# A change to a kernel

A Trainium2 kernel in raw Bass. Each change is traced through the code before it is run; then its result is given, and at the end why.

## The inputs

From the reference program:

~~~python
kernel_name = 'mk_flamingo_gated_d1_seqx_r8_4bc8f0'
~~~

The reference program's inputs, by name, type and shape:

~~~text
x: float32 [32, 64, 512]
ctx_4096: float32 [32, 64, 512]
g_xattn: float32 [1]
g_ffn: float32 [1]
L0_xattn_Wq: float32 [512, 64]
L0_xattn_Wk: float32 [512, 64]
L0_xattn_Wv: float32 [512, 64]
L0_xattn_Wo: float32 [64, 512]
L0_xattn_bo: float32 [64]
L0_xattn_g: float32 [1, 64, 1]
L0_ffn_gate_qweight: int32 [64, 1376]
L0_ffn_gate_scales: float16 [4, 1376]
L0_ffn_gate_zeros: int32 [4, 172]
L0_ffn_up_qweight: int32 [64, 1376]
L0_ffn_up_scales: float16 [4, 1376]
L0_ffn_up_zeros: int32 [4, 172]
L0_ffn_down_qweight: int32 [172, 512]
L0_ffn_down_scales: float16 [11, 512]
L0_ffn_down_zeros: int32 [11, 64]
~~~

## The kernel

This version passes the check below. Parts that the changes do not touch are left out, as marked.

~~~python
from contextlib import ExitStack
import concourse.bass as bass
from concourse import mybir
F32, F32R, BF16, F16, I32 = (mybir.dt.float32, mybir.dt.float32r, mybir.dt.bfloat16, mybir.dt.float16,
                             mybir.dt.int32)
ALU = mybir.AluOpType
ACT = mybir.ActivationFunctionType
AX = mybir.AxisListType
P = 128
BATCH, C, N = 32, 64, 512
HEADS, DH = 8, 64
O = HEADS * DH
OT = O // P
NT = N // P
PAIRS = BATCH // 2
EPS = 1e-5
INTER, GROUP, PACK = 1376, 128, 8
# ... lines 18 to 20 left out
CHUNK = 512
# ... lines 22 to 30 left out
def moments(pool, stats, work, inv_counts, half_eps, minus_half, step, before):
    count = [0]
    def tt(out, a, b, op):
        ins = pool.tensor_tensor(out, a, b, op)
        count[0] += 1
        if count[0] <= 7:
            ins.then_inc(step, 1)
            pool.wait_ge(step, before + count[0])
        return ins
    tt(work[..., 2:4], stats[..., 1:3], stats[..., 4:6], ALU.add)
    tt(work[..., 0:2], work[..., 2:4], inv_counts, ALU.mult)
    tt(work[..., 4:5], stats[..., 1:2], stats[..., 4:5], ALU.subtract)
    tt(work[..., 5:6], work[..., 4:5], half_eps[..., 0:1], ALU.mult)
    tt(work[..., 4:5], work[..., 5:6], work[..., 5:6], ALU.mult)
    tt(work[..., 5:6], work[..., 4:5], work[..., 1:2], ALU.add)
    tt(work[..., 6:7], work[..., 5:6], half_eps[..., 1:2], ALU.add)
    return tt(work[..., 7:8], work[..., 6:7], minus_half, ALU.pow)
def attention(nc, x, ctx, g_xattn, wq, wk, wv, wo, bo, g, matrices, xall, stats2, ident, w_gu, d_int):
    with ExitStack() as st:
# ... lines 50 to 53 left out
        ekT = sb("ekT", [P, 2, NT, O])
# ... lines 55 to 57 left out
        wqT_hi, wqT_lo = sb("wqT_hi", [P, O], F32R), sb("wqT_lo", [P, O], F32R)
        wkT_hi, wkT_lo = sb("wkT_hi", [P, O], F32R), sb("wkT_lo", [P, O], F32R)
# ... lines 60 to 63 left out
        head_sum = sb("head_sum", [P, 2, 32])
        batch_sum = sb("batch_sum", [P, 32])
        minus_half = sb("minus_half", [P, 8])
        ones = sb("ones", [P, 8])
        inv_counts, half_eps = sb("inv_counts", [P, 2]), sb("half_eps", [P, 2])
        bo_col, gate_col, g_col, tanh_col = (sb(n, [P, 1]) for n in ("bo_col", "gate_col", "g_col", "tanh_col"))
        ctx_raw = sb("ctx_raw", [P, 2, N])
        xn = sb("xn", [P, N])
        xs = sb("xs", [P, 2, 2, N], F32R)
        cs = sb("cs", [P, 2, N], F32R)
        stats = sb("stats", [P, 6])
        ln_work = sb("ln_work", [P, 8])
        qmax = sb("qmax", [P, NT, 2, HEADS])
        qmax_rows = sb("qmax_rows", [P, N], F32R)
        kneg = sb("kneg", [P, 2 * OT])
        ksum = sb("ksum", [P, 2 * OT])
        kinv = sb("kinv", [P, 2, 2 * OT])
        ek = sb("ek", [P, 2, OT, N])
        eq = sb("eq", [P, 2, 2, OT, N])
        ctxT = sb("ctxT", [P, NT, P])
        den = sb("den", [P, N])
        den_sq = sb("den_sq", [P, C])
        rden = sb("rden", [P, C])
        rden_parts = sb("rden_parts", [P, 2, C], F32R)
        rden_rows = sb("rden_rows", [P, N], F32R)
        kctxT = sb("kctxT", [P, O])
        fold = sb("fold", [P, 2 * OT, C])
        y0 = sb("y0", [P, N])
        ysq = sb("ysq", [P, N])
        ss_rows = sb("ss_rows", [32, N])
        ss_sq = sb("ss_sq", [P, 8])
        ss_max = sb("ss_max", [P, 8])
# ... lines 96 to 106 left out
        bank = [st.enter_context(nc.psum_tensor(f"bank{i}", [P, 512], F32)) for i in range(8)]
        dve_ring = bank[0:2]
        k_ring = bank[2:4]
        act_ring = bank[4:6]
        small = bank[6:8]
# ... lines 112 to 115 left out
        rden_step, norm_step, ss_bounded, bn2_done, yn_ready, rn_mm = (
            sem(n) for n in ("rden_step", "norm_step", "ss_bounded", "bn2_done", "yn_ready", "rn_mm"))
        loaded = [sem("loaded_even"), sem("loaded_odd")]
        ln_stats, pool_step, rstd_ready, xn_ready = (
            sem(n) for n in ("ln_stats", "pool_step", "rstd_ready", "xn_ready"))
        x_hi, x_lo, c_hi, c_lo = (sem(n) for n in ("x_hi", "x_lo", "c_hi", "c_lo"))
        t_mm, k_mm, q_mm, kt_mm, b_mm = (sem(n) for n in ("t_mm", "k_mm", "q_mm", "kt_mm", "b_mm"))
        t_max, k_max, k_exp, kt_evac, q_exp, q_norm = (
            sem(n) for n in ("t_max", "k_max", "k_exp", "kt_evac", "q_exp", "q_norm"))
        d_mm, a_mm, m_mm, qmaxT_mm, ct_mm, f_mm, ss_mm = (
            sem(n) for n in ("d_mm", "a_mm", "m_mm", "qmaxT_mm", "ct_mm", "f_mm", "ss_mm"))
        d_evac, a_evac, m_evac, qmaxT_evac, ct_evac, y_evac, ss_evac = (
            sem(n) for n in ("d_evac", "a_evac", "m_evac", "qmaxT_evac", "ct_evac", "y_evac", "ss_evac"))
        kinv_ready, rden_ready, rn_ready, x1_done = (
            sem(n) for n in ("kinv_ready", "rden_ready", "rn_ready", "x1_done"))
        den_spread, rden_gathered, ss_spread, rn_gathered = (
            sem(n) for n in ("den_spread", "rden_gathered", "ss_spread", "rn_gathered"))
# ... lines 133 to 144 left out
        def _(sp):
            def load(p, half, par):
                sp.dma_start(xall[:, p, :], x_rows[p]).then_inc(loaded[par], 16)
                sp.dma_start(ctx_raw[:, par, :], ctx_rows[p]).then_inc(loaded[par], 16)
            def row(ap):
                return ap.rearrange("(c one) -> c one", one=1)
            for w, dst in ((wq, wq_sb), (wk, wk_sb), (wv, wv_sb)):
                for twice in range(2):
                    sp.dma_start(dst[:, :, twice, :], w.rearrange("(t p) c -> p t c", p=P)).then_inc(weights_in, 16)
            sp.dma_start(wo_sb[:, :], wo).then_inc(weights_in, 16)
            load(0, 0, 0)
            load(1, 0, 1)
            for b in range(2):
                half = slice(b * C, (b + 1) * C)
                sp.dma_start(bo_col[half, :], row(bo)).then_inc(weights_in, 16)
# ... lines 160 to 165 stand in the diff
                    sp.dma_start(ss_sq[:, :],
                                 ss_rows[0:2, :].rearrange("b (k m) -> b k m", m=8)).then_inc(ss_spread, 16)
                    sp.wait_ge(rn_ready, 2 * r2 + 2)
# ... lines 169 to 186 stand in the diff
                rows = width(k) if kind == 2 and isinstance(k, int) else P
                if not (isinstance(p, int) and p == 2):
                    sp.wait_ge(w_int, p - 2)
                sp.dma_start(zero_packed[:, 0:count * cols // PACK],
                             zeros[bass.ds(k, count), :].rearrange("g w -> (g w)").partition_broadcast(P)
                             ).then_inc(zeros_in, 16)
                for c in range(count):
                    words = qweight[bass.ds((k + c) * (GROUP // PACK), rows // PACK), :]
                    sp.dma_start(packed[0:rows, c * cols:(c + 1) * cols],
                                 words.unsqueeze(1).to_broadcast([rows // PACK, PACK, cols])).then_inc(packed_in, 16)
            def step_and_load(p, i, par, project, combine, residual, weights=None):
# ... lines 198 to 217 left out
        def _(pool):
# ... lines 219 to 241 left out
            rows = head_of_row[:, :, :].rearrange("r bt (e d) -> r bt e d", e=2)
            for part in range(2):
                then(pool.affine_select(out=rows, in_=rows, compare_op=ALU.not_equal, fill=1.0, base=-16 * part,
                                        pattern=[[-2, 2 * OT], [-1, 2], [0, DH]], channel_multiplier=1))
            rows = batch_of_row[:, :].rearrange("r (b c) -> r b c", b=2)
            for part in range(2):
                then(pool.affine_select(out=rows, in_=rows, compare_op=ALU.not_equal, fill=1.0, base=-2 * part,
                                        pattern=[[-1, 2], [0, C]], channel_multiplier=1))
            for e in range(2):
                half = slice(e * DH, (e + 1) * DH)
                for tt in range(2):
                    then(pool.memset(head_sum[half, tt, :].rearrange("o (m f) -> o m f", f=4)[:, :, 2 * tt + e],
                                     float(DH) ** 0.5))
                then(pool.memset(batch_sum[half, :].rearrange("o (m f) -> o m f", f=2)[:, :, e], 1.0))
# ... lines 256 to 262 stand in the diff
                pool.wait_ge(norm_step, r + 1)
                pool.tensor_tensor(rn_parts[:, 0, :], rn_sq[:, :], ones[:, :], ALU.mult).then_inc(rn_ready, 1)
# ... lines 265 to 280 stand in the diff
        def _(act):
            act.wait_ge(weights_T, 1)
            act.activation(wqT_hi[:, :], bank[0][:, :], ACT.Copy).then_inc(wT_hi_ready, 1)
            act.wait_ge(weights_T, 2)
            act.activation(wkT_hi[:, :], bank[1][:, :], ACT.Copy, scale=-1.0).then_inc(wT_hi_ready, 1)
            act.wait_ge(weights_T, 3)
            act.activation(woT[:, :, :].rearrange("p t c -> p (t c)"), bank[2][:, 0:OT * C], ACT.Copy).then_inc(wT_ready, 1)
            act.wait_ge(consts_made, CONSTS_MADE)
            act.activation(spread[:, :, :], head_of_row[:, :, :], ACT.Copy).then_inc(wT_ready, 1)
            act.activation(spread_batch[:, :], batch_of_row[:, :], ACT.Copy).then_inc(wT_ready, 1)
            act.activation(minus_spread[:, :, :], head_of_row[:, :, :], ACT.Copy, scale=-1.0).then_inc(wT_ready, 1)
            act.wait_ge(fold_mm, 1)
            for b in range(2):
                rows = slice(b * C, (b + 1) * C)
                for e in range(2):
                    act.activation(foldT[rows, b, e::2, :], bank[3 + e][rows, :].rearrange("c (h d) -> c h d", d=C)[:, e::2, :],
                                   ACT.Copy).then_inc(fold_ready, 1)
            act.wait_ge(weights_in, 16 * WEIGHT_DMAS)
            act.activation(tanh_col[:, :], tanh_col[:, :], ACT.Tanh).then_inc(gate_parts, 1)
            def ctx_high(p, half, par):
                act.wait_ge(loaded[par], 32 * (half + 1))
                for b in range(2):
                    rows = slice(b * C, (b + 1) * C)
                    act.activation(cs[rows, b, :], ctx_raw[rows, par, :], ACT.Copy).then_inc(c_hi, 1)
            def x_high(p, par):
                act.wait_ge(xn_ready, p + 1)
                for b in range(2):
                    rows = slice(b * C, (b + 1) * C)
                    act.activation(xs[rows, par, b, :], xn[rows, :], ACT.Copy).then_inc(x_hi, 1)
            ctx_high(0, 0, 0)
# ... lines 311 to 362 stand in the diff
                step(2 * i, i, 0, True, True, True)
                step(2 * i + 1, i, 1, True, True, True)
# ... lines 365 to 370 stand in the diff
            pe.wait_ge(weights_in, 16 * WEIGHT_DMAS)
            for w, ps in ((wq_sb, bank[0]), (wk_sb, bank[1])):
                for t in range(OT):
                    last = pe.transpose(ps[:, t * P:(t + 1) * P], w[:, t, :, :].rearrange("p a c -> p (a c)"), ident[:, :])
                last.then_inc(weights_T, 1)
            for t in range(OT):
                last = pe.transpose(bank[2][:, t * C:(t + 1) * C], wo_sb[:, t * P:(t + 1) * P], ident[0:C, 0:C])
            last.then_inc(weights_T, 1)
            pe.wait_ge(wT_ready, 1)
            for h in range(HEADS):
                rows = slice((h % 2) * DH, (h % 2 + 1) * DH)
                last = pe.matmul(bank[3 + h % 2][:, h * C:(h + 1) * C], wv_sb[rows, h // 2, :, :].rearrange("p a c -> p (a c)"),
                                 woT[rows, h // 2, :], start=True, stop=True)
            last.then_inc(fold_mm, 1)
            pe.wait_ge(wT_ready, 4)
            pe.wait_ge(wT_lo_ready, 2)
            pe.wait_ge(fold_ready, 4)
            def step(p, i, par, project, combine, residual):
# ... lines 389 to 439 stand in the diff
                                            qmax[:, t, :, :].rearrange("n b h -> n (b h)"), ident[:, :])
                    last.then_inc(qmaxT_mm, 1)
                def act_ring_free(kind, b, t):
                    if t >= 2:
                        pe.wait_ge(kt_evac if kind == "kt" else q_exp, 8 * p + 4 * b + t - 1)
                    elif kind == "q":
                        pe.wait_ge(kt_evac, 8 * p + 4 * b + t + 3)
                    elif b == 1:
                        pe.wait_ge(q_exp, 8 * p + t + 3)
                    elif not first:
                        pe.wait_ge(q_exp, 8 * p - 1 + t)
                def k_transposed(b, t):
                    act_ring_free("kt", b, t)
                    if t == 0:
                        pe.wait_ge(k_exp, 8 * p + 4 * b + 4)
                    for ot in range(OT):
                        last = pe.transpose(act_ring[t % 2][:, ot * P:(ot + 1) * P], ek[:, b, ot, t * P:(t + 1) * P], ident[:, :])
                    last.then_inc(kt_mm, 1)
                def q_logits(b, t):
                    act_ring_free("q", b, t)
                    if b == 0 and t == 0:
                        pe.wait_ge(qmaxT_evac, p + 1)
                    out, cols = act_ring[t % 2][:, :], slice(t * P, (t + 1) * P)
                    pe.matmul(out, wqT_hi[:, cols], xs[:, par, b, :], start=True, stop=False)
                    pe.matmul(out, wqT_lo[:, cols], xs[:, par, b, :], start=False, stop=False)
                    pe.matmul(out, minus_spread[:, k_slot(b, t), :], qmax_rows[:, :], start=False,
                              stop=True).then_inc(q_mm, 1)
                def fold_context():
                    pe.wait_ge(a_evac, r + 1)
                    for b in range(2):
                        for t in range(OT):
                            for e in range(2):
                                last = pe.matmul(small[1][e * DH:(e + 1) * DH, k_slot(b, t) * C:(k_slot(b, t) + 1) * C],
                                                 kctxT[:, t * P + e * DH:t * P + (e + 1) * DH],
                                                 foldT[:, b, 2 * t + e, :], start=True, stop=True)
                    last.then_inc(m_mm, 1)
                def spread_reciprocals(b, t):
# ... lines 477 to 487 stand in the diff
                              start=True, stop=True).then_inc(b_mm, 1)
                def ctx_transposed():
                    pe.wait_ge(loaded[par], 32 * (i + 1))
                    pe.wait_ge(qmaxT_evac, p + 1)
                    for t in range(NT):
                        last = pe.transpose(small[0][:, t * P:(t + 1) * P], ctx_raw[:, par, t * P:(t + 1) * P], ident[:, :])
                    last.then_inc(ct_mm, 1)
                def spread_inverse_norm():
                    pe.wait_ge(rn_gathered, 32 * (r - 1) + 32)
                    if combine:
                        pe.wait_ge(m_evac, r + 1)
# ... lines 499 to 554 stand in the diff
                step(2 * i, i, 0, True, True, True)
                step(2 * i + 1, i, 1, True, True, True)
            step(PAIRS, PAIRS // 2, 0, False, True, True)
            step(PAIRS + 1, PAIRS // 2, 1, False, False, True)
        @block.vector
        def _(dve):
            for n, (ps, hi, lo, sign) in enumerate(((bank[0], wqT_hi, wqT_lo, 1.0), (bank[1], wkT_hi, wkT_lo, -1.0))):
                dve.wait_ge(wT_hi_ready, n + 1)
                dve.scalar_tensor_tensor(out=lo[:, :], in0=ps[:, :], scalar=sign, in1=hi[:, :].bitcast(F32), op0=ALU.mult,
                                         op1=ALU.subtract).then_inc(wT_lo_ready, 1)
            dve.wait_ge(gate_parts, 1)
            dve.tensor_scalar(gate_col[:, :], g_col[:, :], tanh_col[:, 0:1], float(C) ** 0.5, ALU.mult,
                              ALU.mult).then_inc(gate_parts, 1)
# ... lines 568 to 570 left out
            def unpack(p, kind, k, count):
                cols = count * matrices[kind][0].shape[1]
                rows = width(k) if kind == 2 and isinstance(k, int) else P
# ... lines 574 to 576 left out
                for e in range(PACK):
                    last = dve.tensor_scalar(zero[:, 0:cols].rearrange("p (w e) -> p w e", e=PACK)[:, :, e],
# ... lines 579 to 589 left out
                    word, z = (a.rearrange("p (g n) -> p g n", g=count) for a in (word, z))
                else:
                    out = w_gu[:, kind, bass.ds(k, 1), :]
                    word, z = word.unsqueeze(1), z.unsqueeze(1)
                dve.scalar_tensor_tensor(out=out, in0=word, scalar=1.0, in1=z, op0=ALU.subtract,
                                         op1=ALU.subtract).then_inc(w_int, 1)
            def layernorm_stats(p, half, par):
                masks_made(dve)
                dve.wait_ge(loaded[par], 32 * (half + 1))
                if not (isinstance(p, int) and p == 0):
                    dve.wait_ge(rstd_ready, p)
# ... lines 601 to 649 stand in the diff
                    dve.wait_ge(rden_step, 2 * r + 1)
                    if residual:
                        dve.wait_ge(rden_gathered, 32 * r)
                    dve.tensor_copy(rden_parts[:, 0, :], rden[:, :]).then_inc(rden_step, 1)
# ... lines 654 to 670 stand in the diff
                    dve.tensor_tensor(yn[:, :], y0[:, :], small[1][:, :], ALU.mult).then_inc(yn_ready, 1)
# ... lines 672 to 688 stand in the diff
                step(2 * i, i, 0, True, True, True)
                unpack(2 * i, 0, i - 1, 1)
                step(2 * i + 1, i, 1, True, True, True)
                unpack(2 * i + 1, 1, i - 1, 1)
            with dve.Fori(GH + 1, PAIRS // 2 - 1) as i:
                step(2 * i, i, 0, True, True, True)
                unpack(2 * i, 2, DOWNS * i - DOWNS * (GH + 1), 2)
                step(2 * i + 1, i, 1, True, True, True)
                unpack(2 * i + 1, 2, DOWNS * i - DOWNS * (GH + 1) + 2, 2)
            step(PAIRS - 2, PAIRS // 2 - 1, 0, True, True, True)
            unpack(PAIRS - 2, 2, IT - 3, 2)
# ... lines 700 to 705 left out
def feed_forward(nc, xall, stats2, ident, w_gu, d_int, g_ffn, gate_scales, up_scales, down_scales, out):
    with ExitStack() as st:
# ... lines 708 to 711 left out
        minus_half = sb("minus_half2", [P, PAIRS])
# ... lines 713 to 716 left out
        ln_work = sb("ln_work2", [P, PAIRS, 8])
        rstd = sb("rstd2", [P, PAIRS])
        inv_counts, half_eps = sb("inv_counts2", [P, PAIRS, 2]), sb("half_eps2", [P, PAIRS, 2])
        xn = sb("xn2", [P, 2, N])
# ... lines 721 to 729 left out
        bank = [st.enter_context(nc.psum_tensor(f"ffn_bank{i}", [P, 512], F32)) for i in range(8)]
# ... lines 731 to 735 left out
        rstd_step, xn_ready, xT_mm, xT_hi_ready, xT_lo_ready = (
# ... lines 737 to 748 left out
        def projected(j, it, first=None):
# ... lines 750 to 763 left out
        def _(pool):
# ... lines 765 to 772 left out
            def low_part(j, it, first):
                n, w = IT * j + it, width(it)
                pool.wait_ge(in_hi_ready, n + 1)
                if not (first and it < 2):
                    pool.wait_ge(down_mm, projected(*two_units_back(j, it, first)))
                pool.tensor_tensor(in_lo[0:w, it % 3, :], inter[0:w, :], in_hi[0:w, it % 3, :].bitcast(F32),
                                   ALU.subtract).then_inc(in_lo_ready, 1)
# ... lines 780 to 985 left out
def build(nc, x, ctx, g_xattn, g_ffn, wq, wk, wv, wo, bo, g, gate_q, gate_s, gate_z, up_q, up_s, up_z, down_q, down_s,
          down_z, out):
    with ExitStack() as st:
        xall = st.enter_context(nc.sbuf_tensor("xall", [P, PAIRS, N], F32))
        stats2 = st.enter_context(nc.sbuf_tensor("stats2", [P, PAIRS, 6], F32))
        ident = st.enter_context(nc.sbuf_tensor("ident", [P, P], F32))
# ... lines 992 to 1009 left out
~~~

## The check

Each version is built for the chip and then run in the instruction-level simulator with its race detector on. The run must end, and the outputs must be finite and agree with the reference within bounds. A version can fail by a data race, a semaphore race, a deadlock, NaN or inf, wrong values, a read of memory that it has not written, or a refusal by the build. The simulator fills memory that was never written with NaN and refuses most reads of bytes that still belong to an earlier tile.

## Change 1, to the kernel above

~~~diff
--- before.py
+++ after.py
@@ -160,6 +160,17 @@
                 sp.dma_start(g_col[half, :], g.rearrange("one c two -> (one c) two")).then_inc(weights_in, 16)
             sp.dma_start(tanh_col[:, :], row(g_xattn).to_broadcast([P, 1])).then_inc(weights_in, 16)
             def step(p, i, par, project, combine, residual):
+                if combine:
+                    r = p - 1
+                    sp.wait_ge(d_evac, r + 1)
+                    for grp in range(4):
+                        sp.dma_start(den_sq[32 * grp:32 * grp + 32, :],
+                                     den[32 * grp:32 * grp + 4, :].rearrange("h (k m) -> h k m", m=C)
+                                     ).then_inc(den_spread, 16)
+                    sp.wait_ge(rden_ready, r + 1)
+                    for part in range(2):
+                        sp.dma_start(rden_rows[16 * part:16 * part + 16, :].bitcast(F32).rearrange("r (k m) -> r k m", m=C),
+                                     rden_parts[:, part, :].bitcast(F32)).then_inc(rden_gathered, 16)
                 if residual:
                     r2 = p - 2
                     sp.wait_ge(ss_evac, r2 + 1)
@@ -169,18 +180,6 @@
                     for part in range(2):
                         sp.dma_start(rn_rows[2 * part:2 * part + 2, :].bitcast(F32).rearrange("b (k m) -> b k m", m=8),
                                      rn_parts[:, part, :].bitcast(F32)).then_inc(rn_gathered, 16)
-                if combine:
-                    r = p - 1
-                    sp.wait_ge(d_evac, r + 1)
-                    for grp in range(4):
-                        sp.dma_start(den_sq[32 * grp:32 * grp + 32, :],
-                                     den[32 * grp:32 * grp + 4, :].rearrange("h (k m) -> h k m", m=C)
-                                     ).then_inc(den_spread, 16)
-                if combine:
-                    sp.wait_ge(rden_ready, r + 1)
-                    for part in range(2):
-                        sp.dma_start(rden_rows[16 * part:16 * part + 16, :].bitcast(F32).rearrange("r (k m) -> r k m", m=C),
-                                     rden_parts[:, part, :].bitcast(F32)).then_inc(rden_gathered, 16)
             def load_weights(p, kind, k, count):
                 qweight, _, zeros = matrices[kind]
                 cols = qweight.shape[1]
@@ -256,7 +255,9 @@
             assert made[0] == CONSTS_MADE
             def layernorm(p):
                 pool.wait_ge(ln_stats, p + 1)
-                moments(pool, stats[:, :], ln_work[:, :], inv_counts[:, :], half_eps[:, :], minus_half[:, 0:1], pool_step, 7 * p).then_inc(rstd_ready, 1)
+                moments(pool, stats[:, :], ln_work[:, :], inv_counts[:, :], half_eps[:, :], minus_half[:, 0:1], pool_step,
+                        7 * p).then_inc(rstd_ready, 1)
+                pool.wait_ge(rstd_ready, p + 1)
             def inverse_norm(r):
                 pool.wait_ge(ss_bounded, r + 1)
                 pool.tensor_tensor(rn_sq[:, :], ss_max[:, :], minus_half[:, :], ALU.pow).then_inc(norm_step, 1)
@@ -265,16 +266,34 @@
                 pool.wait_ge(rn_ready, 2 * r + 1)
                 pool.tensor_tensor(rn_parts[:, 1, :], rn_sq[:, :], rn_parts[:, 0, :].bitcast(F32),
                                    ALU.subtract).then_inc(rn_ready, 1)
+                pool.wait_ge(rn_ready, 2 * r + 2)
+            def low_parts(p, hi_ready, raw, split, lo_ready):
+                for b in range(2):
+                    rows, other = slice(b * C, (b + 1) * C), slice((1 - b) * C, (2 - b) * C)
+                    pool.wait_ge(hi_ready, 2 * p + b + 1)
+                    pool.tensor_tensor(split[other, b, :], raw[rows], split[rows, b, :].bitcast(F32),
+                                       ALU.subtract).then_inc(lo_ready, 1)
+                    pool.wait_ge(lo_ready, 2 * p + b + 1)
+            def step(p, par, residual, following=True):
+                if following:
+                    layernorm(p + 1)
+                    low_parts(p + 1, c_hi, ctx_raw[:, 1 - par, :], cs, c_lo)
+                if residual:
+                    inverse_norm(p - 2)
+                if following:
+                    low_parts(p + 1, x_hi, xn[:, :], xs[:, 1 - par], x_lo)
             pool.wait_ge(consts_made, made[0])
             layernorm(0)
-            layernorm(1)
-            layernorm(2)
-            with pool.Fori(2, PAIRS - 1) as p:
-                inverse_norm(p - 2)
-                layernorm(p + 1)
-            inverse_norm(PAIRS - 3)
-            inverse_norm(PAIRS - 2)
-            inverse_norm(PAIRS - 1)
+            low_parts(0, c_hi, ctx_raw[:, 0, :], cs, c_lo)
+            low_parts(0, x_hi, xn[:, :], xs[:, 0], x_lo)
+            step(0, 0, False)
+            step(1, 1, False)
+            with pool.Fori(1, PAIRS // 2 - 1) as i:
+                step(2 * i, 0, True)
+                step(2 * i + 1, 1, True)
+            step(PAIRS - 2, 0, True)
+            for p in range(PAIRS - 1, PAIRS + 2):
+                step(p, p % 2, True, False)
         def k_slot(b, t):
             return b * OT + t
         @block.scalar
@@ -311,52 +330,66 @@
             x_high(0, 0)
             def step(p, i, par, project, combine, residual, last=False):
                 r = p - 1
-                def k_exps(b):
+                first = isinstance(p, int) and p == 0
+                def k_exp_tile(b, t):
+                    n = 8 * p + b * OT + t
+                    act.wait_ge(k_max, n + 1)
+                    if t == 0 and not first:
+                        act.wait_ge(kt_mm, 8 * p - 4 + 4 * b)
+                        if b == 0:
+                            act.wait_ge(kinv_ready, p)
+                    act.activation(ek[:, b, t, :], k_ring[t % 2][:, :], ACT.Exp, bias=kneg[:, k_slot(b, t):k_slot(b, t) + 1],
+                                   scale=-1.0, accum_out=ksum[:, k_slot(b, t):k_slot(b, t) + 1]).then_inc(k_exp, 1)
+                def k_transposed(b, t):
+                    act.wait_ge(kt_mm, 8 * p + 4 * b + t + 1)
+                    act.activation(ekT[:, b, t, :], act_ring[t % 2][:, :], ACT.Copy).then_inc(kt_evac, 1)
+                def q_exp_tile(b, t):
+                    act.wait_ge(q_mm, 8 * p + 4 * b + t + 1)
+                    act.activation(eq[:, par, b, t, :], act_ring[t % 2][:, :], ACT.Exp).then_inc(q_exp, 1)
+                if project:
                     for t in range(OT):
-                        n = 8 * p + b * OT + t
-                        act.wait_ge(k_max, n + 1)
-                        if t == 0 and not first:
-                            act.wait_ge(kt_mm, 8 * p - 4 + 4 * b)
-                            if b == 0:
-                                act.wait_ge(kinv_ready, p)
-                        act.activation(ek[:, b, t, :], k_ring[t % 2][:, :], ACT.Exp, bias=kneg[:, k_slot(b, t):k_slot(b, t) + 1],
-                                       scale=-1.0, accum_out=ksum[:, k_slot(b, t):k_slot(b, t) + 1]).then_inc(k_exp, 1)
-                first = isinstance(p, int) and p == 0
-                if project:
-                    k_exps(0)
+                        k_exp_tile(0, t)
                 if combine:
                     act.wait_ge(d_mm, r + 1)
                     act.activation(den[:, :], small[0][:, :], ACT.Copy).then_inc(d_evac, 1)
                 if project:
-                    k_exps(1)
+                    for t in range(OT - 1):
+                        k_exp_tile(1, t)
+                if residual:
+                    act.wait_ge(f_mm, r)
+                    act.activation(y0[:, :], small[1][:, :], ACT.Identity, bias=bo_col[:, 0:1]).then_inc(y_evac, 1)
+                    act.activation(ysq[:, :], small[1][:, :], ACT.Square, bias=bo_col[:, 0:1]).then_inc(y_evac, 1)
+                if project:
+                    k_exp_tile(1, OT - 1)
+                    k_transposed(0, 0)
+                    k_transposed(0, 1)
+                if residual:
+                    act.wait_ge(ss_mm, r)
+                    act.activation(ss_rows[:, :], small[0][0:32, :], ACT.Copy).then_inc(ss_evac, 1)
+                if project:
+                    k_transposed(0, 2)
+                    act.wait_ge(qmaxT_mm, p + 1)
+                    act.activation(qmax_rows[0:16, :], small[0][0:16, :], ACT.Copy).then_inc(qmaxT_evac, 1)
                 if combine:
                     act.wait_ge(a_mm, r + 1)
                     act.activation(kctxT[:, :], small[1][:, :], ACT.Copy).then_inc(a_evac, 1)
                 if project:
-                    act.wait_ge(qmaxT_mm, p + 1)
-                    act.activation(qmax_rows[0:16, :], small[0][0:16, :], ACT.Copy).then_inc(qmaxT_evac, 1)
+                    k_transposed(0, 3)
                     if not last:
                         act.wait_ge(k_mm, 8 * p + 8)
                         ctx_high(p + 1, i + par, 1 - par)
-                    for b in range(2):
-                        for t in range(NT):
-                            act.wait_ge(kt_mm, 8 * p + 4 * b + t + 1)
-                            act.activation(ekT[:, b, t, :], act_ring[t % 2][:, :], ACT.Copy).then_inc(kt_evac, 1)
-                        if b == 1 and not last:
-                            x_high(p + 1, 1 - par)
-                        for t in range(OT):
-                            act.wait_ge(q_mm, 8 * p + 4 * b + t + 1)
-                            act.activation(eq[:, par, b, t, :], act_ring[t % 2][:, :], ACT.Exp).then_inc(q_exp, 1)
+                    for t in range(OT):
+                        q_exp_tile(0, t)
+                    for t in range(NT):
+                        k_transposed(1, t)
+                    if not last:
+                        x_high(p + 1, 1 - par)
+                    for t in range(OT):
+                        q_exp_tile(1, t)
                     act.wait_ge(ct_mm, p + 1)
                     act.activation(ctxT[:, :, :].rearrange("n t c -> n (t c)"), small[0][:, :], ACT.Copy).then_inc(ct_evac, 1)
-                if combine:
-                    act.wait_ge(f_mm, r + 1)
-                    if residual:
-                        act.wait_ge(yn_ready, r)
-                    act.activation(y0[:, :], small[1][:, :], ACT.Identity, bias=bo_col[:, 0:1]).then_inc(y_evac, 1)
-                    act.activation(ysq[:, :], small[1][:, :], ACT.Square, bias=bo_col[:, 0:1]).then_inc(y_evac, 1)
-                    act.wait_ge(ss_mm, r + 1)
-                    act.activation(ss_rows[:, :], small[0][0:32, :], ACT.Copy).then_inc(ss_evac, 1)
+                if residual:
+                    act.wait_ge(yn_ready, r)
             step(0, 0, 0, True, False, False)
             step(1, 0, 1, True, True, False)
             with act.Fori(1, PAIRS // 2 - 1) as i:
@@ -365,6 +398,7 @@
             step(PAIRS - 2, PAIRS // 2 - 1, 0, True, True, True)
             step(PAIRS - 1, PAIRS // 2 - 1, 1, True, True, True, last=True)
             step(PAIRS, PAIRS // 2, 0, False, True, True)
+            step(PAIRS + 1, PAIRS // 2, 1, False, False, True)
         @block.tensor
         def _(pe):
             pe.wait_ge(consts_made, CONSTS_MADE)
@@ -389,51 +423,50 @@
                 r = p - 1
                 first = isinstance(p, int) and p == 0
                 qpar = 1 - par
-                def t_and_k(b):
-                    for t in range(4):
-                        n = 8 * p + 4 * b + t
-                        if b == 0 and t < 2:
-                            if combine:
-                                if residual:
-                                    pe.wait_ge(q_norm, 8 * r - 1 + t)
-                        else:
-                            pe.wait_ge(t_max, n - 1)
-                        if t == 0:
-                            pe.wait_ge(x_lo, 2 * p + b + 1)
-                        pe.matmul(dve_ring[t % 2][:, :], xs[:, par, b, t * P:(t + 1) * P], wqT_hi[:, :],
-                                  start=True, stop=True).then_inc(t_mm, 1)
-                        if not (first and b == 0 and t < 2):
-                            pe.wait_ge(k_exp, n - 1)
-                        if t == 0:
-                            pe.wait_ge(c_lo, 2 * p + b + 1)
-                        pe.matmul(k_ring[t % 2][:, :], wkT_hi[:, t * P:(t + 1) * P], cs[:, b, :], start=True, stop=False)
-                        pe.matmul(k_ring[t % 2][:, :], wkT_lo[:, t * P:(t + 1) * P], cs[:, b, :],
-                                  start=False, stop=True).then_inc(k_mm, 1)
-                def denominators():
-                    pe.wait_ge(q_exp, 8 * r + 8)
+                def t_and_k(b, t):
+                    n = 8 * p + 4 * b + t
+                    if b == 0 and t < 2:
+                        if residual:
+                            pe.wait_ge(q_norm, 8 * r - 1 + t)
+                    else:
+                        pe.wait_ge(t_max, n - 1)
+                    if t == 0:
+                        pe.wait_ge(x_lo, 2 * p + b + 1)
+                    pe.matmul(dve_ring[t % 2][:, :], xs[:, par, b, t * P:(t + 1) * P], wqT_hi[:, :],
+                              start=True, stop=True).then_inc(t_mm, 1)
+                    if not (first and b == 0 and t < 2):
+                        pe.wait_ge(k_exp, n - 1)
+                    if t == 0:
+                        pe.wait_ge(c_lo, 2 * p + b + 1)
+                    pe.matmul(k_ring[t % 2][:, :], wkT_hi[:, t * P:(t + 1) * P], cs[:, b, :], start=True, stop=False)
+                    pe.matmul(k_ring[t % 2][:, :], wkT_lo[:, t * P:(t + 1) * P], cs[:, b, :],
+                              start=False, stop=True).then_inc(k_mm, 1)
+                def denominators(tt):
+                    if tt == 0:
+                        pe.wait_ge(q_exp, 8 * r + 8)
+                        pe.wait_ge(ct_evac, r + 1)
+                    for grp in range(4):
+                        b, t = grp // 2, 2 * (grp % 2) + tt
+                        last = pe.matmul(small[0][32 * grp:32 * grp + 32, :], head_sum[:, tt, :], eq[:, qpar, b, t, :],
+                                         start=(tt == 0), stop=(tt == 1))
+                    if tt == 1:
+                        last.then_inc(d_mm, 1)
+                def context(t):
+                    if t == 0:
+                        pe.wait_ge(kt_evac, 8 * r + 8)
+                        pe.wait_ge(ct_evac, r + 1)
+                        if residual:
+                            pe.wait_ge(y_evac, 2 * r)
+                    for b in range(2):
+                        last = pe.matmul(small[1][b * C:(b + 1) * C, :], ctxT[:, t, b * C:(b + 1) * C], ekT[:, b, t, :],
+                                         start=(t == 0), stop=(t == NT - 1))
+                    if t == NT - 1:
+                        last.then_inc(a_mm, 1)
+                def q_max_rows():
+                    pe.wait_ge(t_max, 8 * p + 8)
                     if residual:
                         pe.wait_ge(ss_evac, r)
-                    else:
-                        pe.wait_ge(ct_evac, r + 1)
-                    for tt in range(2):
-                        for grp in range(4):
-                            b, t = grp // 2, 2 * (grp % 2) + tt
-                            last = pe.matmul(small[0][32 * grp:32 * grp + 32, :], head_sum[:, tt, :], eq[:, qpar, b, t, :],
-                                             start=(tt == 0), stop=(tt == 1))
-                    last.then_inc(d_mm, 1)
-                def context():
-                    pe.wait_ge(kt_evac, 8 * r + 8)
-                    pe.wait_ge(ct_evac, r + 1)
-                    if residual:
-                        pe.wait_ge(y_evac, 2 * r)
-                    for t in range(NT):
-                        for b in range(2):
-                            last = pe.matmul(small[1][b * C:(b + 1) * C, :], ctxT[:, t, b * C:(b + 1) * C], ekT[:, b, t, :],
-                                             start=(t == 0), stop=(t == NT - 1))
-                    last.then_inc(a_mm, 1)
-                def q_max_rows():
-                    pe.wait_ge(t_max, 8 * p + 8)
-                    if combine:
+                    elif combine:
                         pe.wait_ge(d_evac, r + 1)
                     for t in range(NT):
                         last = pe.transpose(small[0][0:16, t * P:(t + 1) * P],
@@ -477,11 +510,8 @@
                     n = 8 * r + 4 * b + t
                     if b == 0 and t == 0:
                         pe.wait_ge(rden_gathered, 32 * (r + 1))
-                    if b == 0 and t < 2:
-                        if project:
-                            pe.wait_ge(t_max, 8 * p + 8)
-                        else:
-                            pe.wait_ge(q_norm, n - 1)
+                    if b == 0 and t < 2 and project:
+                        pe.wait_ge(t_max, 8 * p + 8)
                     else:
                         pe.wait_ge(q_norm, n - 1)
                     pe.matmul(dve_ring[t % 2][:, :], spread[:, k_slot(b, t), :], rden_rows[:, :],
@@ -499,56 +529,35 @@
                     else:
                         pe.wait_ge(y_evac, 2 * r)
                     pe.matmul(small[1][:, :], spread_batch[:, :], rn_rows[:, :], start=True, stop=True).then_inc(rn_mm, 1)
-                def output():
-                    pe.wait_ge(q_norm, 8 * r + 8)
-                    pe.wait_ge(m_evac, r + 1)
-                    if residual:
-                        pe.wait_ge(yn_ready, r)
-                    for t in range(OT):
-                        for b in range(2):
-                            last = pe.matmul(small[1][b * C:(b + 1) * C, :], fold[:, k_slot(b, t), :], eq[:, qpar, b, t, :],
-                                             start=(t == 0), stop=(t == OT - 1))
-                    last.then_inc(f_mm, 1)
+                def output(t):
+                    if t == 0:
+                        pe.wait_ge(q_norm, 8 * r)
+                        pe.wait_ge(m_evac, r)
+                    for b in range(2):
+                        last = pe.matmul(small[1][b * C:(b + 1) * C, :], fold[:, k_slot(b, t), :], eq[:, par, b, t, :],
+                                         start=(t == 0), stop=(t == OT - 1))
+                    if t == OT - 1:
+                        last.then_inc(f_mm, 1)
                 def squared_norms():
-                    pe.wait_ge(y_evac, 2 * r + 2)
-                    if project:
-                        pe.wait_ge(ct_evac, p + 1)
+                    pe.wait_ge(y_evac, 2 * r)
+                    if combine:
+                        pe.wait_ge(d_evac, r + 1)
                     else:
-                        pe.wait_ge(d_evac, r + 1)
+                        pe.wait_ge(ss_evac, r - 1)
                     pe.matmul(small[0][0:32, :], batch_sum[:, :], ysq[:, :], start=True, stop=True).then_inc(ss_mm, 1)
-                if project:
-                    t_and_k(0)
-                if combine:
-                    denominators()
-                if project:
-                    t_and_k(1)
-                if combine:
-                    context()
-                if project:
-                    q_max_rows()
-                    for t in range(NT):
-                        k_transposed(0, t)
-                if combine:
-                    fold_context()
-                for t in range(OT):
-                    if project:
-                        q_logits(0, t)
-                for b in range(2):
-                    for t in range(OT):
-                        if combine:
-                            spread_reciprocals(b, t)
-                        if project:
-                            if b == 0:
-                                k_transposed(1, t)
-                            else:
-                                q_logits(1, t)
-                    if residual and b == 0:
-                        spread_inverse_norm()
-                if project:
-                    ctx_transposed()
-                if combine:
-                    output()
-                    squared_norms()
+                order = """T00 T01 D0 T02 D1 T03 F0 T10 F1 T11 F2 T12 F3 T13
+                           X00 X01 B00 S A0 A1 X02 B01 N A2 A3 X03 B02 Q00 Q01 M B03 Q02 Q03
+                           X10 B10 X11 B11 X12 B12 X13 B13 R Q10 Q11 Q12 Q13 C"""
+                stages = dict(T=(project, t_and_k), X=(project, k_transposed), Q=(project, q_logits), N=(project, q_max_rows),
+                              C=(project, ctx_transposed), D=(combine, denominators), A=(combine, context),
+                              M=(combine, fold_context), B=(combine, spread_reciprocals), F=(residual, output),
+                              S=(residual, squared_norms), R=(residual, spread_inverse_norm))
+                for name in order.split():
+                    wanted, stage = stages[name[0]]
+                    if wanted:
+                        stage(*(int(digit) for digit in name[1:]))
+                if residual:
+                    pe.wait_ge(yn_ready, r)
             step(0, 0, 0, True, False, False)
             step(1, 0, 1, True, True, False)
             with pe.Fori(1, PAIRS // 2) as i:
@@ -601,49 +610,34 @@
                 dve.bn_stats(stats[:, :], xall[:, p, :]).then_inc(ln_stats, 1)
             def layernorm_apply(p):
                 dve.wait_ge(rstd_ready, p + 1)
+                if not (isinstance(p, int) and p == 0):
+                    dve.wait_ge(x_lo, 2 * p)
                 dve.tensor_scalar(xn[:, :], xall[:, p, :], ln_work[:, 0:1], ln_work[:, 7:8], ALU.subtract,
                                   ALU.mult).then_inc(xn_ready, 1)
-            def low_part(b, hi_ready, count, raw, split, lo_ready):
-                rows, other = slice(b * C, (b + 1) * C), slice((1 - b) * C, (2 - b) * C)
-                dve.wait_ge(hi_ready, count)
-                dve.tensor_tensor(split[other], raw[rows], split[rows].bitcast(F32), ALU.subtract).then_inc(lo_ready, 1)
-            def x_low(p, par):
-                dve.wait_ge(xn_ready, p + 1)
-                for b in range(2):
-                    low_part(b, x_hi, 2 * p + b + 1, xn[:, :], xs[:, par, b, :], x_lo)
-            def ctx_low(p, par):
-                for b in range(2):
-                    low_part(b, c_hi, 2 * p + b + 1, ctx_raw[:, par, :], cs[:, b, :], c_lo)
             layernorm_stats(0, 0, 0)
-            ctx_low(0, 0)
             layernorm_apply(0)
-            x_low(0, 0)
             def step(p, i, par, project, combine, residual, last=False):
                 r, r2 = p - 1, p - 2
-                def maxima(b):
+                def maxima(b, t):
+                    n = 8 * p + 4 * b + t
+                    dve.wait_ge(t_mm, n + 1)
+                    dve.tensor_reduce(qmax[:, t, b, :], dve_ring[t % 2][:, :].rearrange("n (h d) -> n h d", d=DH),
+                                      AX.X, ALU.max).then_inc(t_max, 1)
+                    dve.wait_ge(k_mm, n + 1)
+                    dve.tensor_reduce(kneg[:, k_slot(b, t):k_slot(b, t) + 1], k_ring[t % 2][:, :], AX.X,
+                                      ALU.min).then_inc(k_max, 1)
+                def normalise(b, t):
+                    n = 8 * r + 4 * b + t
+                    dve.wait_ge(b_mm, n + 1)
+                    e = eq[:, 1 - par, b, t, :]
+                    dve.tensor_tensor(e, e, dve_ring[t % 2][:, :], ALU.mult).then_inc(q_norm, 1)
+                if project:
                     for t in range(4):
-                        n = 8 * p + 4 * b + t
-                        dve.wait_ge(t_mm, n + 1)
-                        dve.tensor_reduce(qmax[:, t, b, :], dve_ring[t % 2][:, :].rearrange("n (h d) -> n h d", d=DH),
-                                          AX.X, ALU.max).then_inc(t_max, 1)
-                        dve.wait_ge(k_mm, n + 1)
-                        dve.tensor_reduce(kneg[:, k_slot(b, t):k_slot(b, t) + 1], k_ring[t % 2][:, :], AX.X,
-                                          ALU.min).then_inc(k_max, 1)
-                def normalise(b):
-                    for t in range(OT):
-                        n = 8 * r + 4 * b + t
-                        dve.wait_ge(b_mm, n + 1)
-                        e = eq[:, 1 - par, b, t, :]
-                        dve.tensor_tensor(e, e, dve_ring[t % 2][:, :], ALU.mult).then_inc(q_norm, 1)
-                if project:
-                    maxima(0)
-                if residual:
-                    dve.wait_ge(ss_spread, 16 * (r2 + 1))
-                    dve.tensor_scalar(ss_max[:, :], ss_sq[:, :], 1e-24, None, ALU.max).then_inc(ss_bounded, 1)
-                if project:
+                        maxima(0, t)
                     if not last:
                         layernorm_stats(p + 1, i + par, 1 - par)
-                    maxima(1)
+                    maxima(1, 0)
+                    maxima(1, 1)
                 if combine:
                     dve.wait_ge(den_spread, 64 * (r + 1))
                     dve.reciprocal(rden[:, :], den_sq[:, :]).then_inc(rden_step, 1)
@@ -654,17 +648,27 @@
                     dve.wait_ge(rden_step, 2 * r + 2)
                     dve.tensor_tensor(rden_parts[:, 1, :], rden[:, :], rden_parts[:, 0, :].bitcast(F32),
                                       ALU.subtract).then_inc(rden_ready, 1)
-                if project and not last:
-                    layernorm_apply(p + 1)
-                    ctx_low(p + 1, 1 - par)
+                if project:
+                    maxima(1, 2)
+                    maxima(1, 3)
+                    if not last:
+                        layernorm_apply(p + 1)
                 if combine:
+                    normalise(0, 0)
+                    normalise(0, 1)
+                if residual:
+                    dve.wait_ge(ss_spread, 16 * (r2 + 1))
+                    dve.tensor_scalar(ss_max[:, :], ss_sq[:, :], 1e-24, None, ALU.max).then_inc(ss_bounded, 1)
+                if combine:
+                    normalise(0, 2)
                     dve.wait_ge(m_mm, r + 1)
                     dve.wait_ge(kinv_ready, r + 1)
                     dve.tensor_tensor(fold[:, :, :], small[1][:, :].rearrange("o (s c) -> o s c", c=C),
                                       kinv[:, 1 - par, :].unsqueeze(2).to_broadcast([P, 2 * OT, C]),
                                       ALU.mult).then_inc(m_evac, 1)
-                if combine:
-                    normalise(0)
+                    normalise(0, 3)
+                    for t in range(OT):
+                        normalise(1, t)
                 if residual:
                     dve.wait_ge(rn_mm, r2 + 1)
                     dve.wait_ge(y_evac, 2 * (r2 + 1))
@@ -672,17 +676,13 @@
                     dve.wait_ge(yn_ready, r2 + 1)
                     dve.scalar_tensor_tensor(out=xall[:, r2, :], in0=yn[:, :], scalar=gate_col[:, 0:1],
                                              in1=xall[:, r2, :], op0=ALU.mult, op1=ALU.add).then_inc(x1_done, 1)
+                if project:
+                    dve.wait_ge(k_exp, 8 * p + 8)
+                    dve.reciprocal(kinv[:, par, :], ksum[:, :]).then_inc(kinv_ready, 1)
                 if residual:
                     masks_made(dve)
                     dve.wait_ge(x1_done, r2 + 1)
                     dve.bn_stats(stats2[:, r2, :], xall[:, r2, :]).then_inc(bn2_done, 1)
-                if project and not last:
-                    x_low(p + 1, 1 - par)
-                if combine:
-                    normalise(1)
-                if project:
-                    dve.wait_ge(k_exp, 8 * p + 8)
-                    dve.reciprocal(kinv[:, par, :], ksum[:, :]).then_inc(kinv_ready, 1)
             step(0, 0, 0, True, False, False)
             step(1, 0, 1, True, True, False)
             with dve.Fori(1, GH + 1) as i:
~~~

### Trace

1. The diff in order.
- SP `step`: combine block moved ahead of the residual block (`den_sq`, `rden_rows`, `ss_sq`, `rn_rows`).
- Pool: `layernorm` and `inverse_norm` gain closing waits. New `low_parts` (writes `cs`, `xs`; `c_lo`, `x_lo`) and a `step` loop stepping by pairs.
- Act `step`: k exponentials split into tiles; y0/ysq/ss evacuations for pair p-2 moved to the middle; `ekT` evacuations partly moved ahead of the `a_mm` wait; a step for PAIRS+1 added.
- PE: stages split into tiles and run from the `order` string; `output` and `squared_norms` delayed by a step; closing `yn_ready` wait.
- DVE: low parts removed, maxima and normalise interleaved, `x_lo` wait added in `layernorm_apply`, kinv moved.

2. Pool low parts: are the operands legal and ordered? `pool.tensor_tensor(split[other, b, :], raw[rows], split[rows, b, :].bitcast(F32), ...)` has both inputs in SBUF on the same start partition and no PSUM operand. The output starts 64 partitions away. The old DVE code had this shift; for Pool the Trainium skill does not say whether input and output starts may differ, so a small doubt stays. Ordering: Act fills the high half and increments `x_hi` only after `q_mm` of the previous use of that parity, so the Pool write to `xs[other]` inherits that order. For `cs`, Act waits `k_mm, 8 * p + 8` before `ctx_high`. PE reads after `c_lo` / `x_lo`.

3. Does `xn` get overwritten early? The DVE waits `x_lo, 2 * p` before writing xn for p. For p=3 that is 6, all parts of 0, 1 and 2, which covers both Act's and Pool's reads. Pool indices: steps 0 and 1 do layernorm 1 and 2; the loop i=1..6 covers p=2..13 with `inverse_norm` 0..11; step 14 gives 12; steps 15 to 17 give 13, 14, 15. All 16 are covered.

4. `small[0]` (bank 6) at p=5, r=4. D0 waits `ct_evac` 5, the previous step's last use. S waits `d_evac` 5 after Act's copy to `den`. N waits `ss_evac` 4, which this step's ss copy produces (its r2 is 3). C waits `qmaxT_evac` 6. Each writer follows the reader of the previous contents. At p=17, S waits `ss_evac` 15, step 16's copy. Bank 6 is clean.

5. `small[1]` (bank 7) at p=5. F0 follows step 4's closing `yn_ready` wait, and `m_evac` 4. A0 waits `y_evac` 8, Act's two reads of the F result. M waits `a_evac` 5; R waits `m_evac` 5. The F group is interrupted by T matmuls only in banks 0 to 3, and the A group by X, B and N in banks 4/5, 0/1 and 6, so no start flag clears a partial sum. At p=2, F0 waits `m_evac` 1 from step 1.

6. `eq` parity: F in step p reads `eq[:, par]`, pair p-2. Act's q exponentials for p overwrite that parity after `q_mm`, which comes from matmuls behind F3. The Trainium skill's tensor engine page states that matmuls start and complete in program order, so `q_mm` implies F3 finished. Closed.

7. Removed waits on Act. In the old step the order was `act.wait_ge(a_mm, r + 1)`, the `kctxT` copy, then every `ekT` evacuation. `ekT` is declared `sb("ekT", [P, 2, NT, O])`: a single copy with no parity dimension. Its reader is PE `context(t)`, with operand `ekT[:, b, t, :]` for pair r = p-1. So `a_mm` was what protected the previous pair's `ekT`. The new Act order is k_exp(1,3), `k_transposed(0, 0)`, `k_transposed(0, 1)`, the ss copy, `k_transposed(0, 2)`, the qmax copy, and only then `act.wait_ge(a_mm, r + 1)`. Is there another wait that keeps these three writes behind the reads?

8. By hand at p=1, r=0. PE runs `X00 X01 B00 S A0 A1 X02 B01 N A2 A3 X03`; S is skipped as residual is false. Act's `k_transposed(0, 0)` waits `kt_mm` >= 8+0+0+1 = 9, which X00 provides. X00 stands before A0, so `kt_mm` 9 says nothing about A0. A0 reads `ekT[:, 0, 0, :]`, pair 0, after `kt_evac` >= 8 and `ct_evac` >= 1, both from step 0. B00, between them, even waits for `rden_gathered` >= 32, a DMA round trip, so A0 may well start after Act has written pair 1 into `ekT[:, 0, 0, :]`. Act's earlier waits are k_exp (1,3) through `k_max` 16, produced from T13, also before X00.

9. The same for the others: `k_transposed(0, 1)` waits `kt_mm` 10 (X01), still before A1. `k_transposed(0, 2)` waits `kt_mm` 11 (X02), after A1 but before A2, which reads `ekT[:, 0, 2, :]`. `k_transposed(0, 3)` follows `a_mm` and is safe, as are the b=1 tiles.

10. Could a middle trip close it through the residual work? At p=5, A0 waits `y_evac` 8, which Act increments before k_exp(1,3) and therefore before `k_transposed(0, 0)`. That orders A0 after the y copies, not before the `ekT` write. `ss_mm` comes after tiles 0 and 1; S precedes A0 on PE, so it does not cover A0 either. X02's `kt_evac` wait, 8p+1, orders PE behind Act, the wrong way round. The write and read of `ekT[:, 0, 0:3, :]` stay unordered in every step from p=1 to 15.

11. Deadlock check, briefly. Act's d_mm needs D1, behind T02, which needs only b=0 exponentials. DVE's `den_spread` needs `d_evac`, issued before k_exp(1,0). X02 needs `kt_evac` 8p+1, Act's first tile, after the y copies that F3 feeds. N needs `ss_evac`, fed by S ahead of it. DVE's `m_mm` needs M, behind Q01, which needs `kt_evac` 8p+4, behind `a_evac`, fed by A3. No cycle appears. SP's load lines are left out.

12. Weighing. The Pool partition shift is a slight doubt. The certain finding is the Act overwrite of single-buffered `ekT` tiles (0,0), (0,1) and (0,2) with no wait on the previous pair's context matmuls. It is first reachable at p=1, and the race detector should report it before any value is compared. The forecast is a data race on `ekT` between Act and PE.

Verdict before the run: it fails with a data race (chance of passing: 4 in 100).

### Result

The version failed with a data race.

~~~text
RaceCondition: Single-core race (core 0)
READ(ekT) without proper synchronization with prior op WRITE(ekT) which is Activation instruction #55, but this READ is only synchronized with Activation instructions through #52.
Prior Instruction I-823 : ACT Activation wait:S[kt_mm]>=9 out=[dt.float32@ekT_set:[[4096, 128], [1, 512]]] in=[dt.float32@bank4_set:[[512, 128], [1, 512]], 0, 1, 0] func=ActivationFunctionType.Copy  update:S[kt_evac]++1
Current Instruction I-1449 :  PE Matmult wait:S[ct_evac]>=1 out=[dt.float32@bank7_set:[[512, 64], [1, 512]]] in=[dt.float32@ekT_set:[[4096, 128], [1, 512]], dt.float32@ctxT_set:[[512, 128], [1, 64]]] start_tensor_calc=True stop_tensor_calc=False tile_size=(128, 64) tile_position=(0, 0) 
~~~

## Trying a fix

Steps 7 to 10 found this fault. The message is its p=1 case: I-823, waiting `kt_mm` >= 9, is `k_transposed(0, 0)`, Activation instruction #55; I-1449, waiting `ct_evac` >= 1, is a matmul of A0, known synchronized only through #52.

~~~diff
--- before.py
+++ after.py
@@ -342,4 +342,6 @@
                                    scale=-1.0, accum_out=ksum[:, k_slot(b, t):k_slot(b, t) + 1]).then_inc(k_exp, 1)
                 def k_transposed(b, t):
+                    if combine and b == 0:
+                        act.wait_ge(a_mm, 4 * r + t + 1)
                     act.wait_ge(kt_mm, 8 * p + 4 * b + t + 1)
                     act.activation(ekT[:, b, t, :], act_ring[t % 2][:, :], ACT.Copy).then_inc(kt_evac, 1)
@@ -372,5 +374,5 @@
                     act.activation(qmax_rows[0:16, :], small[0][0:16, :], ACT.Copy).then_inc(qmaxT_evac, 1)
                 if combine:
-                    act.wait_ge(a_mm, r + 1)
+                    act.wait_ge(a_mm, 4 * r + 4)
                     act.activation(kctxT[:, :], small[1][:, :], ACT.Copy).then_inc(a_evac, 1)
                 if project:
@@ -461,6 +463,5 @@
                         last = pe.matmul(small[1][b * C:(b + 1) * C, :], ctxT[:, t, b * C:(b + 1) * C], ekT[:, b, t, :],
                                          start=(t == 0), stop=(t == NT - 1))
-                    if t == NT - 1:
-                        last.then_inc(a_mm, 1)
+                    last.then_inc(a_mm, 1)
                 def q_max_rows():
                     pe.wait_ge(t_max, 8 * p + 8)
~~~

Each `context(t)` now counts on `a_mm`, so Act overwrites `ekT[:, 0, t, :]` only after both batches' tile t was read; the b=1 tiles follow the full count. No cycle appears: A0 and A1 precede X02 and N, `ss_evac` precedes the wait for A2, and X03 needs only `kt_evac` 8p+2. No space is added. The risks are a left-out user of `a_mm` with the old count, and another fault hidden behind the first. Chance of passing: 84 in 100.

The patched version passed the check.

The pass confirms that per-tile counts on `a_mm` cure the race and that `act.wait_ge(a_mm, 4 * r + 4)` keeps the meaning of the old full count; the patched version was not run on a chip. The change's interleaving and PE order stay. What is given up is any overlap of Act's first three `ekT` copies with the context matmuls that read the same tiles. The wait is redundant at t=3, where the full count already came. No further place needs mending in the printed lines.

## Why change 1 failed

A part of a single-copy buffer that another engine reads may be rewritten only behind a wait that implies that engine's last read of that part. Before the change Act's `a_mm` wait stood ahead of every `ekT` evacuation, and PE issued `context()` ahead of `k_transposed`, so even `kt_mm` implied the reads.

The rule comes from code and message; the Trainium skill's architecture page adds that engines synchronise only through semaphores. A chip could therefore be harmed: nothing stops A0 from multiplying pair 1's `ekT` with pair 0's `ctxT`.

The trace in hindsight. The forecast was right, and steps 7 to 9 decided it. Step 7 credits `a_mm` with the old protection; the old PE order gave a second one that it leaves out. The failing version reached the simulator and the patched version passed, so the check accepts the Pool operands of step 2; a chip was not tried. Step 11 set the SP load lines aside; the patched version ended even with tighter waits on Act. Its pass also agrees with steps 3 to 6 on `xn`, banks 6 and 7 and `eq`, which the failing run, stopped at the race, had left open.

To carry over. When stages are interleaved over a buffer that keeps one copy for successive pairs, check for each moved write that its own wait, or an earlier one on its engine, implies the previous pair's last read of the bytes it writes; a wait on a producer placed before that read in its queue does not by itself.
